# A change to a kernel

A Trainium2 kernel in raw Bass. Each change is traced through the code before it is run; then its result is given, and at the end why.

## The inputs

From the reference program:

~~~python
kernel_name = 'mk_decoder_preln_d2_seqx_r4_7cac3d'
~~~

The reference program's inputs, by name, type and shape:

~~~text
x: float32 [2, 1024, 256]
ctx_1024: float32 [2, 77, 256]
fside_BxSxS2_0: float32 [2, 1024, 77]
L0_attn_in_proj_w: float32 [1024, 256]
L0_attn_conv_w: float32 [512, 1, 4]
L0_attn_conv_b: float32 [512]
L0_attn_x_proj_w: float32 [48, 512]
L0_attn_dt_proj_w: float32 [512, 16]
L0_attn_dt_proj_b: float32 [512]
L0_attn_A_log: float32 [512, 16]
L0_attn_D: float32 [512]
L0_attn_out_proj_w: float32 [256, 512]
L0_xattn_Wq: float32 [256, 256]
L0_xattn_bq: float32 [256]
L0_xattn_Wk: float32 [256, 256]
L0_xattn_bk: float32 [256]
L0_xattn_Wv: float32 [256, 256]
L0_xattn_bv: float32 [256]
L0_xattn_Wo: float32 [256, 256]
L0_xattn_bo: float32 [256]
L0_xattn_distance_scaling: float32 []
L0_ffn_wg: float32 [256, 8]
L0_ffn_w1: float32 [8, 256, 1024]
L0_ffn_w2: float32 [8, 1024, 256]
L1_attn_ln1_g: float32 [256]
L1_attn_ln1_b: float32 [256]
L1_attn_ln2_g: float32 [256]
L1_attn_ln2_b: float32 [256]
L1_attn_ln3_g: float32 [256]
L1_attn_ln3_b: float32 [256]
L1_attn_w_pot: float32 [256, 2]
L1_attn_b_pot: float32 [2]
L1_attn_w_bk: float32 [2, 256]
L1_attn_b_bk: float32 [256]
L1_attn_w_qkv: float32 [256, 1536]
L1_attn_b_qkv: float32 [1536]
L1_attn_w_out: float32 [512, 256]
L1_attn_b_out: float32 [256]
L1_attn_w_ff1: float32 [256, 1024]
L1_attn_b_ff1: float32 [1024]
L1_attn_w_ff2: float32 [1024, 256]
L1_attn_b_ff2: float32 [256]
L1_xattn_Wq: float32 [256, 256]
L1_xattn_bq: float32 [256]
L1_xattn_Wk: float32 [256, 256]
L1_xattn_bk: float32 [256]
L1_xattn_Wv: float32 [256, 256]
L1_xattn_bv: float32 [256]
L1_xattn_Wo: float32 [256, 256]
L1_xattn_bo: float32 [256]
L1_ffn_gate_w: float32 [8, 256]
L1_ffn_w1: float32 [8, 1024, 256]
L1_ffn_w2: float32 [8, 256, 1024]
L1_ffn_w3: float32 [8, 1024, 256]
~~~

## The kernel

This version passes the check below. Parts that the changes do not touch are left out, as marked.

~~~python
from contextlib import ExitStack
import concourse.bass as bass
from concourse import mybir
from concourse.bass import ds
ALU = mybir.AluOpType
ACT = mybir.ActivationFunctionType
F32 = mybir.dt.float32
BF16 = mybir.dt.bfloat16
U32 = mybir.dt.uint32
AX_X = mybir.AxisListType.X
P = 128
B, S, D = 2, 1024, 256
T = B * S
NT = T // P
# ... lines 15 to 39 left out
class LayerNorm:
# ... lines 41 to 65 left out
    def act(self, act):
# ... lines 67 to 70 left out
        for t in range(NT):
            act.wait_ge(self.tp_ready, t + 1)
            bank = self.banks[t % len(self.banks)]
            if self.gain is None:
                act.activation(self.dstT[:, :, t * P:(t + 1) * P],
                               bank[:, 0:D].rearrange("p (k n) -> p k n", k=KD), ACT.Copy).then_inc(self.xt_ready, 1)
            else:
                for k in range(KD):
                    ins = act.activation(self.dstT[:, k, t * P:(t + 1) * P], bank[:, k * P:(k + 1) * P], ACT.Identity,
                                         bias=self.bias[:, k:k + 1], scale=self.gain[:, k:k + 1])
# ... lines 81 to 111 left out
    g.ps = ctx.enter_context(nc.psum_tensor("ps", [P, 8, 512], F32))
    g.PS = [g.ps[:, i, :] for i in range(8)]
# ... lines 114 to 134 left out
HB = S // 512
RING = 3
def mamba(g, a):
    nc = g.nc
    PS = g.PS
    with ExitStack() as ctx:
# ... lines 141 to 179 left out
        y_ready, y_used, gy_ready = sem("y_ready"), sem("y_used"), sem("gy_ready")
        o_ready, o_used = sem("o_ready"), sem("o_used")
# ... lines 182 to 188 left out
        with nc.Block() as block:
# ... lines 190 to 194 left out
            def _(pool):
# ... lines 196 to 202 left out
                with pool.Fori(0, B) as b:
                    for blk in range(NBLK):
                        for it in range(ITS):
                            n, c = it // CPB, CPB * blk + it % CPB
                            step = blk * ITS + it
                            if it == 0:
                                pool.wait_ge(dtx_ready, (b + 1) * CI * HB)
# ... lines 210 to 216 left out
            def _(pe):
# ... lines 218 to 220 left out
                with pe.Fori(0, B) as b:
# ... lines 222 to 224 left out
                    for f in range(2 * CI):
                        for h in range(HB):
# ... lines 227 to 233 left out
                    for h in range(HB):
# ... lines 235 to 240 left out
                    for h in range(HB):
# ... lines 242 to 251 left out
                    def broadcast(blk, n):
                        m = blk * NS + n
                        for w in range(2):
                            for h in range(HB):
# ... lines 256 to 262 left out
                    for blk in range(NBLK):
                        if blk == 0:
                            broadcast(0, 0)
                        for it in range(ITS):
# ... lines 267 to 270 left out
                            if it < CPB:
# ... lines 272 to 274 left out
                                else:
                                    pe.wait_ge(y_used, b * (NBLK * 4) + 4 * blk)
                            pe.wait_ge(hc_ready, b * (NBLK * ITS) + step + 1)
                            for h in range(HB):
# ... lines 279 to 281 left out
                    for t in range(TB):
                        if t == 0:
                            pe.wait_ge(gy_ready, (b + 1) * CI * HB)
# ... lines 285 to 289 left out
                        ins.then_inc(o_ready, 1)
            @block.scalar
            def _(act):
# ... lines 293 to 298 left out
                with act.Fori(0, B) as b:
# ... lines 300 to 303 left out
                    for f in range(2 * CI):
                        for h in range(HB):
                            act.wait_ge(in_ready, b * 16 + k + 1)
                            if f < CI:
                                dst, fn = XC[:, f, DC - 1 + h * 512:DC - 1 + (h + 1) * 512], ACT.Copy
# ... lines 309 to 312 left out
                    for h in range(HB):
# ... lines 314 to 317 left out
                    for h in range(HB):
                        act.wait_ge(xp_ready, b * 2 + h + 1)
                        act.activation(XP[0:112, h * 512:(h + 1) * 512], PS[4 + h][0:112, :], ACT.Copy).then_inc(xp_used, 1)
                    ch.enter(b, 8)
                    for k in range(CI * HB):
# ... lines 323 to 328 left out
                        ch(act.activation(V(1, k), V(0, k), ACT.Exp, scale=-1.0))
                        act.activation(V(2, k), V(1, k), ACT.Ln, bias=1.0).then_inc(log_ready, 1)
                    for blk in range(NBLK):
                        def copy_bc(n):
                            m = blk * NS + n
                            for w in range(2):
                                for h in range(HB):
# ... lines 336 to 339 left out
                                    act.activation(BC[:, w, n % 2, h * 512:(h + 1) * 512], PS[4 + 2 * w + h][:, :],
                                                   ACT.Copy).then_inc(bc_copied, 1)
                        for it in range(ITS):
# ... lines 343 to 350 left out
                            act.activation(dA[:, step % RING, :], DT[:, c, :], ACT.Exp,
                                           scale=nA[:, c, n:n + 1]).then_inc(da_ready, 1)
                ch.leave(B)
            @block.vector
            def _(dve):
# ... lines 356 to 359 left out
                with dve.Fori(0, B) as b:
                    dve.wait_ge(o_ready, b * TB)
                    ch.enter(b, HB * CI * 3 + HB * 5 + HB * CI * 5)
                    for h in range(HB):
# ... lines 364 to 374 left out
                    for h in range(HB):
# ... lines 376 to 388 left out
                    for k in range(CI * HB):
# ... lines 390 to 403 left out
                    for blk in range(NBLK):
# ... lines 405 to 419 left out
                        for c in range(CPB):
                            for h in range(HB):
                                cc_, s = CPB * blk + c, slice(h * 512, (h + 1) * 512)
                                dve.scalar_tensor_tensor(GY[:, cc_, s], XS[:, cc_, s], skip[:, cc_:cc_ + 1],
                                                         PS[2 * c + h][:, :], ALU.mult, ALU.add).then_inc(y_used, 1)
                                dve.wait_ge(y_used, b * 8 + 4 * blk + 2 * c + h + 1)
                                dve.tensor_tensor(GY[:, cc_, s], GY[:, cc_, s], Z[:, cc_, s], ALU.mult).then_inc(gy_ready, 1)
                    for t in range(TB):
                        dve.wait_ge(o_ready, b * TB + t + 1)
# ... lines 429 to 438 left out
def attention(g, a, pre, sparse):
    nc = g.nc
    ps, PS = g.ps, g.PS
    with ExitStack() as ctx:
# ... lines 443 to 481 left out
        bo_added = sem("bo_added")
        k_ready, kt_ready, kbd_ready = sem("k_ready"), sem("kt_ready"), sem("kbd_ready")
# ... lines 484 to 488 left out
        tpa_ready, pta_ready, ot_ready, otc_ready, o_ready, x_ready = (
            sem("tpa_ready"), sem("pta_ready"), sem("ot_ready"), sem("otc_ready"), sem("o_ready"), sem("x_ready"))
# ... lines 491 to 499 left out
        with nc.Block() as block:
# ... lines 501 to 524 left out
            def _(pool):
# ... lines 526 to 540 left out
                with pool.Fori(0, NT) as i:
                    pool.wait_ge(ln.xn_ready, i + 1)
                    row = g.X[:, ds(i, 1), :].rearrange("p a d -> p (a d)")
                    pool.tensor_tensor(row, row, bo[:, :], ALU.add).then_inc(bo_added, 1)
# ... lines 545 to 552 left out
            def _(pe):
# ... lines 554 to 566 left out
                pe.wait_ge(kt_ready, KD)
# ... lines 568 to 641 left out
                for i in range(NT + 2):
                    if not sparse:
                        round_(i + 2)
                    elif i >= 2:
                        if i >= 3:
                            pe.wait_ge(x_ready, i - 2)
                        project(i - 2).then_inc(o_ready, 1)
# ... lines 649 to 653 left out
            def _(act):
                act.wait_ge(loaded, ALL)
                ch = Chain(act, act_chain)
                if not sparse:
# ... lines 658 to 661 left out
                    act.activation(LB[:, :, :], LB[:, :, :], ACT.Copy, scale=scaling[:, 1:2]).then_inc(lb_ready, 1)
                act.activation(bq[:, :], bq[:, :], ACT.Copy, scale=HD ** -0.5).then_inc(bq_scaled, 1)
                for k in range(KD):
                    act.wait_ge(k_ready, k + 1)
                    act.activation(KT[:, k, :], PS[4 + k][:, 0:B * SK], ACT.Identity, bias=bk[:, k:k + 1]).then_inc(kt_ready, 1)
# ... lines 667 to 669 left out
                for j in range(T // 512):
                    for f in range(KD):
                        act.wait_ge(q_ready, k + 1)
                        act.activation(QT[:, f, j * 512:(j + 1) * 512], PS[4 + k % 2][:, :], ACT.Identity,
                                       bias=bq[:, f:f + 1], scale=HD ** -0.5).then_inc(q_used, 1)
                        k += 1
                def out_steps(i, u):
                    fn = ACT.Relu if sparse else ACT.Copy
# ... lines 678 to 684 left out
                if sparse:
                    with act.Fori(0, NT // 2) as j:
                        for u in range(2):
                            act.wait_ge(sc_ready, 2 * j + u + 1)
                            act.activation(SC[:, ds(2 * j + u, 1), :, :].rearrange("p a (q h) s -> p (a q) (h s)", q=4),
                                           score_view(4 * u), ACT.Copy).then_inc(sc_copied, 1)
# ... lines 691 to 693 left out
                def outputs(i, u):
                    act.wait_ge(ot_ready, i + 1)
                    act.activation(OT[:, u, :], PS[7][:, 0:D], ACT.Copy).then_inc(otc_ready, 1)
# ... lines 697 to 711 left out
            def _(dve):
# ... lines 713 to 719 left out
                for h in range(2):
                    for b in range(B):
                        dve.wait_ge(kt_ready, h + 1)
# ... lines 723 to 777 left out
                dve.wait_ge(bo_added, NT)
                if sparse:
# ... lines 780 to 783 left out
                    def output(i):
                        dve.wait_ge(o_ready, i + 1)
# ... lines 786 to 895 left out
def ffn0(g, a):
    nc, PS = g.nc, g.PS
    with ExitStack() as ctx:
# ... lines 899 to 923 left out
        with nc.Block() as block:
# ... lines 925 to 1006 left out
            def _(act):
# ... lines 1008 to 1010 left out
                for e in range(E):
                    for s in range(CB):
                        act.wait_ge(dtp_ready, CB * e + s + 1)
                        act.activation(DIT[:, e % 2, :, s * P:(s + 1) * P], PS[s][:, 0:D].rearrange("p (k n) -> p k n", k=KD),
                                       ACT.Copy).then_inc(dit_ready, 1)
                    for s in range(CB):
# ... lines 1017 to 1019 left out
                        act.activation(EO[:, e % 2, s, :], PS[5 + s][:, 0:D], ACT.Copy).then_inc(eo_copied, 1)
# ... lines 1021 to 1055 left out
def ffn1(g, a):
    nc, PS = g.nc, g.PS
    I32 = mybir.dt.int32
    with ExitStack() as ctx:
# ... lines 1060 to 1096 left out
        with nc.Block() as block:
# ... lines 1098 to 1207 left out
            def _(act):
# ... lines 1209 to 1212 left out
                def rows(k):
                    act.wait_ge(dtp_ready, k + 1)
                    act.activation(DIT[:, k % 2, :, :], PS[6][:, 0:D].rearrange("p (k n) -> p k n", k=KD), ACT.Copy).then_inc(dit_ready, 1)
                rows(0)
                for k in range(MB + 1):
# ... lines 1218 to 1222 left out
                    if k >= 1:
                        for hf in range(2):
                            act.wait_ge(htp_ready, 2 * (k - 1) + hf + 1)
                            act.activation(HT[:, (k - 1) % 2, 4 * hf:4 * hf + 4, :], PS[4][:, :].rearrange("p (c n) -> p c n", c=4),
                                           ACT.Copy).then_inc(ht_ready, 1)
# ... lines 1228 to 1230 left out
                        act.activation(EO[:, (k - 1) % 2, :], PS[7 if k % 2 else 5][:, 0:D], ACT.Copy).then_inc(eo_copied, 1)
# ... lines 1232 to 1314 left out
ETA, DT_STEP, FLOOR = 0.1, 0.01, 0.1
# ... lines 1316 to 1326 left out
def resolvent(g, a, Hrow, XN, gamma):
    nc, PS = g.nc, g.PS
    with ExitStack() as ctx:
# ... lines 1330 to 1365 left out
        with nc.Block() as block:
# ... lines 1367 to 1416 left out
            def _(act):
# ... lines 1418 to 1424 left out
                for q, t in enumerate((sp, sg)):
                    act.wait_ge(abs_in, q + 1)
                    ch(act.activation(t[:, 1, :], t[:, 0, :], ACT.Abs))
                    ch(act.activation(t[:, 2, :], t[:, 1, :], ACT.Exp, scale=-1.0))
# ... lines 1429 to 1533 left out
def hebbian(g, a, Hrow, XN, gamma):
    nc, PS, ps = g.nc, g.PS, g.ps
    NP = PAIRS
    with ExitStack() as ctx:
# ... lines 1538 to 1546 left out
        ks, dec = sb("ks", [P, NT]), sb("dec", [P, NT])
# ... lines 1548 to 1550 left out
        KS = sb("KS", [P, 2, NP * P])
        QS = sb("QS", [P, 2, NP, P])
        PTm = sb("PTm", [P, 2, 2 * NP, P])
        HB = sb("HB", [P, 2, NP, P])
        WS = sb("WS", [P, NP, P])
        KVm = sb("KVm", [P, NP, P])
        ln = LayerNorm(g, ctx, "h_ln", Hrow, XN, g.XT, PS[0:4], g2, b2)
        loaded, chain, act_chain, consts = sem("loaded"), sem("chain"), sem("act_chain"), sem("consts")
        lc_ready, lc_copied, lb_ready, lb_used, dm_in, dm_out, eb_ready = (
            sem(n) for n in ("lc_ready", "lc_copied", "lb_ready", "lb_used", "dm_in", "dm_out", "eb_ready"))
        bo_added, ws_clear = sem("bo_added"), sem("ws_clear")
        qk_ready, qk_used, v_ready, vv_ready, vp_ready = (sem(n) for n in ("qk_ready", "qk_used", "v_ready", "vv_ready", "vp_ready"))
        kt_ready, ks_ready, s_ready, pt_ready, qs_ready = (sem(n) for n in ("kt_ready", "ks_ready", "s_ready", "pt_ready", "qs_ready"))
        o_ready, hb_ready, kv_ready, ws_ready, y_ready, y_used = (
            sem(n) for n in ("o_ready", "hb_ready", "kv_ready", "ws_ready", "y_ready", "y_used"))
        names = [(g2[:, :], "h_g2"), (b2[:, :], "h_b2"), (w_qkv[:, :, :], "h_w_qkv"), (w_out[:, :, :], "h_w_out"),
                 (b_qk[:, :], "h_b_qk"), (b_v[:, :], "h_b_v"), (b_out[:, :], "h_b_out")]
        ALL = 16 * len(names)
        GT = 4
        with nc.Block() as block:
            @block.sync
            def _(s):
                for dst, name in names:
                    src = a[name]
                    if src.shape[0] == 1:
                        src = src.to_broadcast([P, src.shape[1]])
                    s.dma_start(dst, src).then_inc(loaded, 16)
            @block.gpsimd
            def _(pool):
                pool.memset(blockd[:, :], 0.0).then_inc(consts, 1)
                pool.memset(VP[:, :, :, :], 0.0).then_inc(consts, 1)
                pool.wait_ge(consts, 2)
                pool.memset(blockd[0:HDW, 0:HDW], 1.0).then_inc(consts, 1)
                pool.wait_ge(consts, 3)
                pool.memset(blockd[HDW:P, HDW:P], 1.0).then_inc(consts, 1)
                pool.wait_ge(consts, 4)
                pool.wait_ge(loaded, ALL)
                for t in range(NT):
                    pool.wait_ge(ln.xn_ready, t + 1)
                    pool.tensor_tensor(Hrow[:, t, :], Hrow[:, t, :], b_out[:, :], ALU.add).then_inc(bo_added, 1)
                for t in range(NT):
                    r = t % 2
                    pool.wait_ge(vv_ready, t + 1)
                    if t >= 2:
                        pool.wait_ge(o_ready, t - 1)
                    v = VV[:, r, :].rearrange("p (q h e) -> p q h e", h=2, e=HDW)
                    vp = VP[:, r, :, :].rearrange("p (q h) e -> p q h e", h=2)
                    pool.tensor_copy(vp[:, :, 0, 0:HDW], v[:, :, 0, :]).then_inc(vp_ready, 1)
                    pool.tensor_copy(vp[:, :, 1, HDW:P], v[:, :, 1, :]).then_inc(vp_ready, 1)
                    pool.wait_ge(qk_used, 8 * (t // GT + 1))
                    pool.wait_ge(eb_ready, 4)
                    tt = t % GT
                    pool.tensor_tensor(QS[:, r, :, :], QK[:, (t // GT) % 2, 0:NP, tt * P:(tt + 1) * P],
                                       EB[:, t:t + 1, :].to_broadcast([P, NP, P]), ALU.mult).then_inc(qs_ready, 1)
            @block.tensor
            def _(pe):
                ln.pe(pe)
                pe.matmul(PS[4][:, 0:NT], g.upper[:, :], gamma[:, :], start=True, stop=True).then_inc(lc_ready, 1)
                pe.matmul(PS[5][:, 0:NT], g.ones[:, :], gamma[:, :], start=True, stop=True).then_inc(lc_ready, 1)
                for j in range(4):
                    if j >= 2:
                        pe.wait_ge(lb_used, j - 1)
                    for c in range(4):
                        t = 4 * j + c
                        ins = pe.matmul(PS[6 + j % 2][:, c * P:(c + 1) * P], gamma[:, t:t + 1].to_broadcast([P, P]), g.upper[:, :],
                                        start=True, stop=True)
                    ins.then_inc(lb_ready, 1)
                pe.wait_ge(loaded, ALL)
                def group(j):
                    pe.wait_ge(ln.xt_ready, GT * (j + 1) if j else NT)
                    for f in range(2 * NP):
                        n = 8 * j + f
                        if n >= 2:
                            pe.wait_ge(qk_used, n - 1)
                        for kd in range(KD):
                            ins = pe.matmul(PS[n % 2][:, :], w_qkv[:, kd, f * P:(f + 1) * P], g.XT[:, kd, j * 512:(j + 1) * 512],
                                            start=(kd == 0), stop=(kd == KD - 1))
                        ins.then_inc(qk_ready, 1)
                def tile_in(t):
                    r, tt = (t // GT) % 2, t % GT
                    if t >= 1:
                        pe.wait_ge(vv_ready, t)
                    for kd in range(KD):
                        ins = pe.matmul(PS[2][:, :], g.XT[:, kd, t * P:(t + 1) * P], w_qkv[:, kd, 2 * NP * P:3 * NP * P],
                                        start=(kd == 0), stop=(kd == KD - 1))
                    ins.then_inc(v_ready, 1)
# ... lines 1637 to 1642 stand in the diff
                    if t >= 1:
                        pe.wait_ge(pt_ready, t)
                    else:
                        pe.wait_ge(lc_copied, 2)
                    for h in range(2 * NP):
                        q, lo = h // 2, HDW * (h % 2)
                        ins = pe.matmul(PS[4 + h % 2][:, q * P:(q + 1) * P], QK[lo:lo + HDW, r, NP + q, tt * P:(tt + 1) * P],
                                        QK[lo:lo + HDW, r, q, tt * P:(tt + 1) * P], start=True, stop=True)
                    ins.then_inc(s_ready, 1)
                def tile_out(t):
                    r = t % 2
                    pe.wait_ge(pt_ready, t + 1)
                    pe.wait_ge(vp_ready, 2 * (t + 1))
                    pe.wait_ge(qs_ready, t + 1)
                    if t >= 1:
                        pe.wait_ge(hb_ready, t)
                        pe.wait_ge(ws_ready, t)
                    else:
                        pe.wait_ge(lb_used, 4)
                        pe.wait_ge(consts, 4)
                        pe.wait_ge(ws_clear, 1)
                    for q in range(NP):
                        out = PS[6][:, q * P:(q + 1) * P]
                        for h in range(2):
                            pe.matmul(out, VP[:, r, 2 * q + h, :], PTm[:, r, h * NP + q, :], start=(h == 0), stop=False)
                        ins = pe.matmul(out, WS[:, q, :], QS[:, r, q, :], start=False, stop=True)
                    ins.then_inc(o_ready, 1)
                    pe.wait_ge(ks_ready, t + 1)
                    for q in range(NP):
                        ins = pe.matmul(PS[7][:, q * P:(q + 1) * P], KS[:, r, q * P:(q + 1) * P], VV[:, r, q * P:(q + 1) * P],
# ... lines 1673 to 1688 stand in the diff
                act.wait_ge(loaded, ALL)
                ln.act(act)
                for q, (dst, bank) in enumerate(((Lc, 4), (Lt, 5))):
                    act.wait_ge(lc_ready, q + 1)
                    act.activation(dst[:, :], PS[bank][:, 0:NT], ACT.Copy).then_inc(lc_copied, 1)
                for j in range(4):
                    act.wait_ge(lb_ready, j + 1)
                    act.activation(EB[:, 4 * j:4 * j + 4, :], PS[6 + j % 2][:, :].rearrange("p (t n) -> p t n", n=P), ACT.Exp,
                                   scale=-DT_STEP).then_inc(eb_ready, 1)
                act.wait_ge(dm_in, 1)
# ... lines 1699 to 1718 stand in the diff
                ln.dve(dve)
                dve.wait_ge(lc_copied, 2)
                for j in range(4):
                    dve.wait_ge(eb_ready, j + 1)
                    for c in range(4):
                        t = 4 * j + c
                        ins = dve.tensor_scalar(DM[:, t, :], PS[6 + j % 2][:, c * P:(c + 1) * P], Lc[:, t:t + 1], 0.0,
                                                ALU.subtract, ALU.max)
                    ins.then_inc(lb_used, 1)
                dve.tensor_tensor(ks[:, :], Lt[:, :], Lc[:, :], ALU.subtract).then_inc(dm_in, 1)
                dve.wait_ge(dm_out, 1)
                ch.add(dve.tensor_scalar(ks[:, :], ks[:, :], ETA, None, ALU.mult))
                ch.add(dve.tensor_scalar(DM[:, :, :], DM[:, :, :], ETA, None, ALU.mult))
                ch.sync()
                ch(dve.tensor_tensor(DM[:, :, :], DM[:, :, :], g.upper[:, :].unsqueeze(1).to_broadcast([P, NT, P]), ALU.mult))
                dve.sem_inc(dm_out, 1)
                dve.memset(WS[:, :, :], 0.0).then_inc(ws_clear, 1)
# ... lines 1736 to 1742 stand in the diff
                        dve.wait_ge(kv_ready, t - 1)
                        dve.wait_ge(vp_ready, 2 * (t - 1))
                    dve.tensor_tensor(VV[:, r, :], PS[2][:, :], b_v[:, :], ALU.add).then_inc(vv_ready, 1)
                    dve.wait_ge(s_ready, t + 1)
                    if t >= 2:
# ... lines 1748 to 1753 stand in the diff
                        dve.memset(WS[:, :, :], 0.0).then_inc(ws_ready, 1)
                    else:
                        ch(dve.tensor_tensor(KVm[:, :, :], PS[7][:, :].rearrange("p (q n) -> p q n", n=P),
                                             blockd[:, :].unsqueeze(1).to_broadcast([P, NP, P]), ALU.mult))
# ... lines 1758 to 1765 stand in the diff
        sb = lambda n, s, dt=F32: ctx.enter_context(nc.sbuf_tensor("g_" + n, s, dt))
        sem = g.semaphores("g_")
        g3, b3 = sb("g3", [P, KD]), sb("b3", [P, KD])
        w1, w2 = sb("w1", [P, KD, F]), sb("w2", [P, FC, D])
        bf1, bf2 = sb("bf1", [P, FC]), sb("bf2", [P, D])
        GH = sb("GH", [P, 2, FC, 512])
        ln = LayerNorm(g, ctx, "g_ln", Hrow, XN, g.XT, PS[0:4], g3, b3)
        loaded, sums = sem("loaded"), sem("sums")
        h_ready, h_used, y_ready, y_used = sem("h_ready"), sem("h_used"), sem("y_ready"), sem("y_used")
        names = [(g3[:, :], "h_g3"), (b3[:, :], "h_b3"), (w1[:, :, :], "h_w_ff1"), (w2[:, :, :], "h_w_ff2"),
                 (bf1[:, :], "h_b_ff1"), (bf2[:, :], "h_b_ff2")]
        ALL = 16 * len(names)
        with nc.Block() as block:
            @block.sync
            def _(s):
                for dst, name in names:
                    src = a[name]
                    if src.shape[0] == 1:
                        src = src.to_broadcast([P, src.shape[1]])
                    s.dma_start(dst, src).then_inc(loaded, 16)
            @block.gpsimd
            def _(pool):
                pool.wait_ge(loaded, ALL)
                for t in range(NT):
                    pool.tensor_tensor(g.X[:, t, :], g.X[:, t, :], bf2[:, :], ALU.add).then_inc(sums, 1)
                for t in range(NT):
                    pool.wait_ge(sums, NT + t)
                    pool.tensor_tensor(g.X[:, t, :], g.X[:, t, :], Hrow[:, t, :], ALU.add).then_inc(sums, 1)
            @block.tensor
            def _(pe):
                ln.pe(pe)
                pe.wait_ge(loaded, ALL)
                def up(j):
                    pe.wait_ge(ln.xt_ready, 4 * (j + 1) if j else NT)
                    for f in range(FC):
                        n = FC * j + f
                        if n >= 4:
                            pe.wait_ge(h_used, n - 3)
                        for kd in range(KD):
                            ins = pe.matmul(PS[n % 4][:, :], w1[:, kd, f * P:(f + 1) * P], g.XT[:, kd, j * 512:(j + 1) * 512],
                                            start=(kd == 0), stop=(kd == KD - 1))
                        ins.then_inc(h_ready, 1)
                def down(j):
                    pe.wait_ge(h_used, FC * (j + 1))
                    for c in range(4):
                        t = 4 * j + c
                        if t >= 4:
                            pe.wait_ge(y_used, t - 3)
                        for f in range(FC):
                            ins = pe.matmul(PS[4 + t % 4][:, 0:D], GH[:, j % 2, f, c * P:(c + 1) * P], w2[:, f, :],
                                            start=(f == 0), stop=(f == FC - 1))
                        ins.then_inc(y_ready, 1)
                up(0)
                for j in range(4):
                    if j + 1 < 4:
                        up(j + 1)
                    down(j)
            @block.scalar
            def _(act):
                act.wait_ge(loaded, ALL)
                ln.act(act)
                for n in range(4 * FC):
                    j, f = n // FC, n % FC
                    act.wait_ge(h_ready, n + 1)
                    if j >= 2:
                        act.wait_ge(y_ready, 4 * (j - 1))
                    act.activation(GH[:, j % 2, f, :], PS[n % 4][:, :], ACT.Gelu_apprx_tanh, bias=bf1[:, f:f + 1]).then_inc(h_used, 1)
            @block.vector
            def _(dve):
                ln.dve(dve)
                dve.wait_ge(sums, 2 * NT)
                for t in range(NT):
                    dve.wait_ge(y_ready, t + 1)
                    dve.tensor_tensor(g.X[:, t, :], g.X[:, t, :], PS[4 + t % 4][:, 0:D], ALU.add).then_inc(y_used, 1)
STAGES = [mamba, xattn0, ffn0, mixer1, xattn1, ffn1]
def build(nc, a, out, which=range(6)):
    g = G(nc)
    with ExitStack() as ctx:
        setup(g, ctx, a)
        g.end_stage()
# ... lines 1846 to 1918 left out
~~~

## The check

Each version is built for the chip and then run in the instruction-level simulator with its race detector on. The run must end, and the outputs must be finite and agree with the reference within bounds. A version can fail by a data race, a semaphore race, a deadlock, NaN or inf, wrong values, a read of memory that it has not written, or a refusal by the build. The simulator fills memory that was never written with NaN and refuses most reads of bytes that still belong to an earlier tile.

## Change 1, to the kernel above

~~~diff
--- before.py
+++ after.py
@@ -1637,6 +1637,8 @@
                     pe.wait_ge(qk_used, 8 * (t // GT + 1))
                     if t >= 1:
                         pe.wait_ge(ks_ready, t)
+                    if t >= 2:
+                        pe.wait_ge(y_used, t - 1)
                     for q in range(NP):
                         ins = pe.transpose(PS[3][:, q * P:(q + 1) * P], QK[:, r, NP + q, tt * P:(tt + 1) * P], g.ident[:, :])
                     ins.then_inc(kt_ready, 1)
@@ -1673,16 +1675,17 @@
                                         start=True, stop=True)
                     ins.then_inc(kv_ready, 1)
                     pe.wait_ge(hb_ready, t + 1)
-                    pe.wait_ge(ks_ready, t + 1)
+                    pe.wait_ge(ks_ready, min(t + 2, NT))
                     for q in range(NP):
                         ins = pe.matmul(PS[3][:, 0:D], HB[:, r, q, :], w_out[:, q, :], start=(q == 0), stop=(q == NP - 1))
                     ins.then_inc(y_ready, 1)
-                    pe.wait_ge(y_used, t + 1)
-                for t in range(NT):
-                    if t % GT == 0:
+                for t in range(NT + 1):
+                    if t < NT and t % GT == 0:
                         group(t // GT)
-                    tile_in(t)
-                    tile_out(t)
+                    if t < NT:
+                        tile_in(t)
+                    if t >= 1:
+                        tile_out(t - 1)
             @block.scalar
             def _(act):
                 ch = Chain(act, act_chain)
@@ -1699,20 +1702,24 @@
                 act.activation(DM[:, :, :], DM[:, :, :], ACT.Exp, scale=-DT_STEP)
                 act.activation(ks[:, :], ks[:, :], ACT.Exp, scale=-DT_STEP)
                 act.activation(dec[:, :], Lt[:, :], ACT.Exp, scale=-DT_STEP).then_inc(dm_out, 1)
-                for t in range(NT):
-                    if t % GT == 0:
+                for t in range(NT + 1):
+                    if t < NT and t % GT == 0:
                         for f in range(2 * NP):
                             n = 8 * (t // GT) + f
                             act.wait_ge(qk_ready, n + 1)
                             act.activation(QK[:, (t // GT) % 2, f, :], PS[n % 2][:, :], ACT.Identity, bias=b_qk[:, f:f + 1]).then_inc(qk_used, 1)
-                    act.wait_ge(kt_ready, t + 1)
-                    if t == 0:
-                        act.wait_ge(dm_out, 2)
-                    if t >= 2:
-                        act.wait_ge(kv_ready, t - 1)
-                    act.activation(KS[:, t % 2, :], PS[3][:, :], ACT.Copy, scale=ks[:, t:t + 1]).then_inc(ks_ready, 1)
-                    act.wait_ge(o_ready, t + 1)
-                    act.activation(HB[:, t % 2, :, :], PS[6][:, :].rearrange("p (q n) -> p q n", n=P), ACT.Copy).then_inc(hb_ready, 1)
+                    if t < NT:
+                        act.wait_ge(kt_ready, t + 1)
+                        if t == 0:
+                            act.wait_ge(dm_out, 2)
+                        if t >= 2:
+                            act.wait_ge(kv_ready, t - 1)
+                        act.activation(KS[:, t % 2, :], PS[3][:, :], ACT.Copy, scale=ks[:, t:t + 1]).then_inc(ks_ready, 1)
+                    if t >= 1:
+                        act.wait_ge(o_ready, t)
+                        if t >= 3:
+                            act.wait_ge(y_ready, t - 2)
+                        act.activation(HB[:, (t - 1) % 2, :, :], PS[6][:, :].rearrange("p (q n) -> p q n", n=P), ACT.Copy).then_inc(hb_ready, 1)
             @block.vector
             def _(dve):
                 ch = Chain(dve, chain)
@@ -1736,7 +1743,7 @@
                 dve.wait_ge(consts, 4)
                 dve.wait_ge(ws_clear, 1)
                 dve.wait_ge(loaded, ALL)
-                for t in range(NT):
+                def tile_in(t):
                     r = t % 2
                     dve.wait_ge(v_ready, t + 1)
                     if t >= 2:
@@ -1748,6 +1755,7 @@
                         dve.wait_ge(o_ready, t - 1)
                     dve.tensor_tensor(PTm[:, r, :, :], ps[:, 4:6, :].rearrange("p b (h n) -> p (b h) n", n=P),
                                       DM[:, t:t + 1, :].to_broadcast([P, 2 * NP, P]), ALU.mult).then_inc(pt_ready, 1)
+                def tile_out(t):
                     dve.wait_ge(kv_ready, t + 1)
                     dve.wait_ge(o_ready, t + 1)
                     if t % TB == TB - 1:
@@ -1758,8 +1766,13 @@
                         dve.scalar_tensor_tensor(WS[:, :, :], WS[:, :, :], dec[:, t:t + 1], KVm[:, :, :], ALU.mult, ALU.add).then_inc(ws_ready, 1)
                     dve.wait_ge(ws_ready, t + 1)
                     dve.wait_ge(y_ready, t + 1)
-                    dve.wait_ge(bo_added, NT)
                     dve.tensor_tensor(Hrow[:, t, :], Hrow[:, t, :], PS[3][:, 0:D], ALU.add).then_inc(y_used, 1)
+                dve.wait_ge(bo_added, NT)
+                for t in range(NT + 1):
+                    if t < NT:
+                        tile_in(t)
+                    if t >= 1:
+                        tile_out(t - 1)
 def gelu_ffn(g, a, Hrow, XN):
     nc, PS = g.nc, g.PS
     with ExitStack() as ctx:
~~~

### Trace

**Step 1. Hunks in order.**
- PE `tile_in`: adds `pe.wait_ge(y_used, t - 1)` for t >= 2 before the transposes into PS[3].
- PE `tile_out`: the wait before the y matmul becomes `ks_ready, min(t + 2, NT)`. The trailing `pe.wait_ge(y_used, t + 1)` is removed. The loop runs NT + 1 trips: `group`, `tile_in(t)`, `tile_out(t - 1)`.
- ACT: same skew. KS(t) from PS[3], then HB(t-1) from PS[6], with a new wait `y_ready, t - 2` for t >= 3.
- DVE: the body is split into `tile_in` (VV, PTm) and `tile_out` (KVm, WS, Hrow). It is skewed by one, and `bo_added` is waited on once before the loop.

NT is 16, TB is presumably 8 (S/P) and GT is 4.

**Step 2. Names and operands.** Does DVE `tile_out` use `r`, now local to `tile_in`? Its printed statements touch WS, KVm, PS[7], `blockd`, `dec[:, t:t + 1]`, Hrow and PS[3], with no `r`. PE `tile_out` sets `r = t % 2` itself. No operand shape or memory changes.

**Step 3. QK ring.** At trip 8 `group(2)` leads ACT to write QK[:, 0], last used by tiles 0 to 3. The PE reads of those tiles precede the matmuls that raise `qk_ready`, and the Trainium skill's TensorE page says matmuls complete in program order. Pool's QS reads of tiles 0 to 3 are covered because `tile_out(6)` waited for `qs_ready` 7 before `group(2)`. Tile 7's QS sits in half 1, which is rewritten only by `group(3)`, by which time `qs_ready` 11 has been seen. The ring holds.

**Step 4. KS, VV, PTm, HB, WS.**
- KS(t) overwrites KS(t-2), read by kv(t-2). ACT waits `kv_ready, t - 1`, and that count is exactly kv(t-2).
- VV(t) waits `kv_ready, t - 1` and `vp_ready, 2 * (t - 1)`, covering both readers of VV(t-2).
- PTm(t) waits `o_ready, t - 1`, which is o(t-2).
- HB(t-1) overwrites HB(t-3), read by y(t-3). The new wait is `y_ready, t - 2`, equal to y(t-3). At t=3 that is `y_ready` 1, so HB(2) follows y(0). Before the change ACT's `o_ready` wait ordered this, since o(t) follows y(t-2) on the PE; it still does, and the new line repeats the edge.
- WS(t') is written after `o_ready, t + 1`, and o(t'+1) waits `ws_ready, t'+1`. Covered.
- Pool's VP(t) waits `o_ready, t - 1`, unchanged and still o(t-2). QS(t) follows that same wait in pool order.

**Step 5. Banks other than 3.**
- PS[2]: v(t) waits `vv_ready, t`.
- PS[4] and PS[5]: scores(t) wait `pt_ready, t`. Scores(0) write PS[4:6] after `lc_copied` 2.
- PS[6]: o(t') waits `hb_ready, t'`; o(0) waits `lb_used` 4.
- PS[7]: kv(t') follows the `ws_ready, t'` wait. That increment comes after the chained KVm read of kv(t'-1). On a reset tile PS[7] is not read.

Each bank has a wait between its reader and its next writer.

**Step 6. Deadlock, first trips.**
- Trip 0: PE `group(0)`, v(0), transposes(0), scores(0). ACT makes QK and KS(0). DVE makes VV(0) and PTm(0).
- Trip 1: `tile_in(1)` needs `vv_ready` 1, `ks_ready` 1, `pt_ready` 1, all available. `tile_out(0)` produces o(0) and kv(0). ACT trip 1 makes KS(1), giving `ks_ready` 2, then HB(0). y(0) waits `ks_ready` 2 and proceeds. DVE trip 1 finishes `tile_in(1)`, then adds y(0), giving `y_used` 1.
- Trip 2: `tile_in(2)` waits `y_used` 1, satisfied.
- Trip 4: `group(1)` needs ACT past HB(2), which needs o(2) and y(0), both issued on PE trip 3 or earlier.
- Trip 16: `min(17, 16)` gives `ks_ready` 16, which is reachable.

No cycle appears.

**Step 7. `bo_added` hoisted.** Pool's first loop depends on `ln.xn_ready`, constants and loads, with no dependence on the later DVE loop. All 16 increments arrive, and every Hrow add still follows them.

**Step 8. PS[3], steady state.** The order of users is transposes(t), ACT read KS(t), y(t-1), DVE read of y(t-1), transposes(t+1).
- Transposes(t) overwrite y(t-2), whose DVE read is `y_used` number t-1. The wait is `y_used, t - 1`, which matches.
- y(t') overwrites transposes(t'+1), whose ACT read is `ks_ready` number t'+2. The wait matches.
- y(t') also needs the DVE read of y(t'-1) to be over. That is supplied only indirectly, by `tile_in(t'+1)` having waited for `y_used` t'. For t'=1, `tile_in(2)` waits for 1. For t'=7, `tile_in(8)` waits for 7. For t'=14, `tile_in(15)` waits for 14. All good.

**Step 9. PS[3], last tile.** For t'=15, trip t=16 has `if t < NT: tile_in(t)` false. What orders y(15) after the DVE read of y(14)? The needed value is `y_used` 15, and the greatest ever waited for is 14, in `tile_in(15)`. The other waits in `tile_out(15)`:
- `pt_ready` 16 and `vp_ready` 32 depend on DVE `tile_in(15)`, which DVE issues before `tile_out(14)`.
- `qs_ready` 16 depends on pool and QK/EB.
- `ws_ready` 15 is raised in DVE `tile_out(14)`, but before its `y_ready` wait and its `Hrow ... PS[3][:, 0:D]` add.
- `hb_ready` 15 and 16 come from ACT, which waits `o_ready` 16 and `y_ready` 14, with nothing about `y_used`.
- `ks_ready` 16 was raised on ACT trip 15, after `kv_ready` 14, and carries no read of y(14).

None includes the completion of `y_used` 15. The PE writes PS[3][:, 0:D] with y(15) while DVE may still read the same columns for tile 14. The removed `pe.wait_ge(y_used, t + 1)` was the edge. In time, o(15), kv(15) and the HB(15) copy lie between, so the values may come out right, but no semaphore orders the pair. The PSUM page adds that a TensorE write and a VectorE read of one bank and quadrant collide when simultaneous.

**Step 10. After the loop.** The DVE read of y(15) waits `y_ready` 16. The semaphores only rise within the loop, each with one incrementing engine among those changed, so no ambiguous wait appears.

**Step 11. Weighing.** Ring indices, counts and progress hold everywhere except the final drain trip. There the PS[3] write of y(15) is unordered against the DVE read of y(14), on every schedule in the ordering sense. The forecast is that the race detector reports a data race on bank 3; wrong values would be secondary and unlikely.

Verdict before the run: it fails with a data race (chance of passing: 4 in 100).

### Result

The version failed with a data race.

~~~text
PsumBankConflict: PSUM bank conflict (core 0): PE WRITE(ps) and the earlier DVE READ(ps) both use PSUM bank 3, partitions 0-31, and nothing orders them: the earlier instruction is DVE instruction #1602 and engine PE is only synchronized with DVE instructions through #1601.
Prior Instruction I-8956 : DVE TensorTensor wait:S[h_y_ready]>=15 out=[dt.float32@Hrow_set+3584:[[4096, 128], [1, 256]]] in=[dt.float32@Hrow_set+3584:[[4096, 128], [1, 256]], dt.float32@ps_set+1536:[[4096, 128], [1, 256]]] op=AluOpType.add  update:S[h_y_used]++1
Current Instruction I-8400 :  PE Matmult wait:S[h_ks_ready]>=16 out=[dt.float32@ps_set+1536:[[4096, 128], [1, 256]]] in=[dt.float32@h_w_out_set:[[1024, 128], [1, 256]], dt.float32@h_HB_set+512:[[1024, 128], [1, 128]]] start_tensor_calc=True stop_tensor_calc=False tile_size=(128, 128) tile_position=(0, 0) 
~~~

## Trying a fix

Step 9 found it. DVE #1602, with `S[h_y_ready]>=15`, is the tile 14 add reading PS[3]; PE, synchronized only through #1601, writes y(15) after `S[h_ks_ready]>=16`. The repair must supply `y_used` 15 directly before that matmul, because no later `tile_in` runs.

~~~diff
--- before.py
+++ after.py
@@ -1677,4 +1677,6 @@
                     pe.wait_ge(hb_ready, t + 1)
                     pe.wait_ge(ks_ready, min(t + 2, NT))
+                    if t >= 1:
+                        pe.wait_ge(y_used, t)
                     for q in range(NP):
                         ins = pe.matmul(PS[3][:, 0:D], HB[:, r, q, :], w_out[:, q, :], start=(q == 0), stop=(q == NP - 1))
~~~

At t = 15 the new wait asks for `y_used` 15, the completed add of tile 14. That add needs only y(14) and earlier work, so no cycle arises. For t from 1 to 14, `tile_in(t + 1)` already waited for the same count, so nothing is tightened. The skew stays. The remaining risk is a second conflict that the first report hid; the printed rings and banks recount cleanly. Chance of passing: 93 in 100.

The patched version passed the check.

The patched version passed, which confirms that the wait for `y_used` 15 closes the reported conflict and that no second fault shows in the check; it was not run on a chip. The patch cures the fault. For `t` from 1 to 14 the wait repeats the edge from `tile_in(t + 1)`, so it adds no order, and the skew stays whole. The wait need not stand directly before the matmul: any place on the PE after y(14) and before y(15) would order the pair.

## Why change 1 failed

The reader of a bank must be ordered before the next writer, on another engine, of the same bank and quadrant. The message says that nothing orders the two, and the Trainium skill's PSUM page that a TensorE write and a VectorE read at once in one bank and quadrant raise an error and mostly spoil the read. Before the change, `pe.wait_ge(y_used, t + 1)` protected these lines. On a chip the work in between may keep the two apart; whether they would ever meet is unclear.

The trace in hindsight. Step 9 decided it, by recounting every wait in `tile_out(15)`, after step 8 had shown that the other tiles draw the edge from the preceding `tile_in`. "TB is presumably 8" in step 1 is a guess, since its definition is left out; nothing in the finding rests on it. The pass of the patched version agrees with the closures of steps 3 to 7 on the rings, the other banks, the absence of deadlock and `bo_added`. The trace named no second fault.

To carry over. When a loop is skewed and a buffer's release wait moves into the leading half, check the drain trip, where that half is skipped. Compare the release count its last writer needs with the highest count that engine has waited for, directly or through a wait on another semaphore that is raised after that release.
